# A change to a kernel

A Trainium2 kernel in raw Bass. Each change is traced through the code before it is run; then its result is given, and at the end why.

## The inputs

From the reference program:

~~~python
kernel_name = 'mk_dlrm_tower_d1_rec_r8_60fe41'
~~~

The reference program's inputs, by name, type and shape:

~~~text
dense_ctx: float32 [512, 16]
ids: int32 [512, 32]
tbl_0: float32 [12500, 64]
tbl_1: float32 [12500, 64]
tbl_2: float32 [12500, 64]
tbl_3: float32 [125000, 64]
tbl_4: float32 [1000, 64]
tbl_5: float32 [12500, 64]
tbl_6: float32 [1250, 64]
tbl_7: float32 [1000, 64]
tbl_8: float32 [1250, 64]
tbl_9: float32 [1250, 64]
tbl_10: float32 [12500, 64]
tbl_11: float32 [1000, 64]
tbl_12: float32 [1250, 64]
tbl_13: float32 [125000, 64]
tbl_14: float32 [125000, 64]
tbl_15: float32 [1000, 64]
tbl_16: float32 [1000, 64]
tbl_17: float32 [12500, 64]
tbl_18: float32 [12500, 64]
tbl_19: float32 [1000, 64]
tbl_20: float32 [12500, 64]
tbl_21: float32 [1000, 64]
tbl_22: float32 [1250, 64]
tbl_23: float32 [1000, 64]
tbl_24: float32 [1250, 64]
tbl_25: float32 [1250, 64]
tbl_26: float32 [1250, 64]
tbl_27: float32 [1000, 64]
tbl_28: float32 [1000, 64]
tbl_29: float32 [1250, 64]
tbl_30: float32 [1000, 64]
tbl_31: float32 [1000, 64]
W_top1: float32 [272, 512]
b_top1: float32 [512]
W_top2: float32 [512, 256]
b_top2: float32 [256]
W_top3: float32 [256, 1]
L0_rec_kernel: float32 [64, 496, 64]
L0_rec_W: float32 [256, 496]
L0_rec_b: float32 [256]
~~~

## The kernel

This version passes the check below.

~~~python
from contextlib import ExitStack
import concourse.bass as bass
from concourse import mybir
FIELDS, DIM = 32, 64
PAIRS = FIELDS * (FIELDS - 1) // 2
PAIR_SPLIT = 4
PBLOCK = PAIRS // PAIR_SPLIT
BATCH, ROWS = 512, 128
TILES = BATCH // ROWS
STEPS = TILES // 2
D1, CTX, H1, H2 = 256, 16, 512, 256
ACT_SHARE = 0.42
KCHUNK = 32 * DIM
def first_column(j):
    return (j // 2) * (j // 2 - 1) * DIM if j % 2 == 0 else (j // 2) ** 2 * DIM
KCOLS = first_column(FIELDS + 1)
KCHUNKS = KCOLS // KCHUNK
def cut_units():
    units = []
    for j in range(1, FIELDS):
        parts = 1 if j <= 16 else 2 if j < FIELDS - 2 else 3
        edges = [j * c // parts for c in range(parts + 1)]
        cuts = [(a, b - a) for a, b in zip(edges, edges[1:])]
        units += [(j, i, n, max(1, round(n * ACT_SHARE))) for i, n in cuts]
    return units
UNITS_OF = cut_units()
UNITS = len(UNITS_OF)
SEED = 2 * UNITS
DVE_SUMS = UNITS - 1
T_BUFFERS = 3
PRODUCT_BUFFERS = 6
assert UNITS % T_BUFFERS == 0 and UNITS % PRODUCT_BUFFERS == 0
TAIL_STAGES = 5
TAIL_AFTER = (10, 14, 18, 22, 26)
def starts_pair(u):
    j, i0, *_ = UNITS_OF[u]
    return i0 == 0 and j == max(1, j // 2 * 2)
def last_unit(pair):
    return max(u for u, (j, *_) in enumerate(UNITS_OF) if j // 2 <= pair)
def build(nc, tables, ids, k_cols, w_pairs, b_pairs, ctx_t, w1, b1, w2, b2, w3, y):
    f32, i32 = mybir.dt.float32, mybir.dt.int32
    ALU, ACT, AX = mybir.AluOpType, mybir.ActivationFunctionType, mybir.AxisListType
    ctx = ExitStack()
    with ctx:
        def sb(name, shape, dt=f32):
            return ctx.enter_context(nc.sbuf_tensor(name, shape, dt))
        def sem(name):
            return ctx.enter_context(nc.semaphore(name))
        k_sb = sb("k_sb", [128, KCOLS])
        ids_sb = sb("ids_sb", [ROWS, TILES, FIELDS], i32)
        rows_id = [sb(f"rows_id{h}", [ROWS, FIELDS], i32) for h in range(2)]
        emb = [sb(f"emb{h}", [ROWS, FIELDS * DIM]) for h in range(2)]
        emb_t = [[sb(f"emb_t{s}{p}", [128, ROWS]) for p in range(2)] for s in range(2)]
        product = [sb(f"product{g}", [ROWS, 16, DIM]) for g in range(PRODUCT_BUFFERS)]
        pij = [sb(f"pij{h}", [ROWS, PAIRS]) for h in range(2)]
        pij_t = sb("pij_t", [PBLOCK, PAIR_SPLIT, ROWS])
        z_t = sb("z_t", [128, D1 // 128, ROWS])
        h1_t = sb("h1_t", [128, H1 // 128, ROWS])
        h2_t = sb("h2_t", [128, H2 // 128, ROWS])
        y_row = sb("y_row", [1, ROWS + BATCH])
        ident = sb("ident", [128, 128])
        w_pairs_sb = sb("w_pairs_sb", [PBLOCK, PAIR_SPLIT, D1])
        b_pairs_sb = sb("b_pairs_sb", [128, D1 // 128])
        ctx_sb = sb("ctx_sb", [CTX, ROWS + BATCH])
        w1z_sb = sb("w1z_sb", [128, D1 // 128, H1])
        w1c_sb = sb("w1c_sb", [CTX, H1])
        b1_sb = sb("b1_sb", [128, H1 // 128])
        w2_sb = sb("w2_sb", [128, H1 // 128, H2])
        b2_sb = sb("b2_sb", [128, H2 // 128])
        w3_sb = sb("w3_sb", [128, H2 // 128])
        t_ps = [ctx.enter_context(nc.psum_tensor(f"t_ps{p}", [ROWS, 16, DIM], f32))
                for p in range(T_BUFFERS)]
        emb_ps = ctx.enter_context(nc.psum_tensor("emb_ps", [128, 512], f32))
        tail_ps = ctx.enter_context(nc.psum_tensor("tail_ps", [128, 512], f32))
        ids_loaded = sem("ids_loaded")
        ids_copied = sem("ids_copied")
        gathered = [[sem(f"gathered{h}_{m}") for m in range(FIELDS // 2)] for h in range(2)]
        k_loaded = [sem(f"k_loaded{c}") for c in range(KCHUNKS)]
        weights_loaded = sem("weights_loaded")
        zeroed = sem("zeroed")
        ident_ready = sem("ident_ready")
        emb_in_psum = sem("emb_in_psum")
        emb_t_ready = sem("emb_t_ready")
        t_ready = sem("t_ready")
        product_ready = sem("product_ready")
        act_summed = sem("act_summed")
        dve_summed = sem("dve_summed")
        tail_mm = sem("tail_mm")
        tail_out = sem("tail_out")
        y_stored = sem("y_stored")
        gathers_begun = sem("gathers_begun")
        WEIGHTS = [(w_pairs_sb[:, :, :], w_pairs), (b_pairs_sb[:, :], b_pairs),
                   (w1z_sb[:, :, :], w1[0:D1, :].rearrange("(c p) o -> p c o", p=128)),
                   (ctx_sb[:, :], ctx_t), (w1c_sb[:, :], w1[D1:D1 + CTX, :]), (b1_sb[:, :], b1),
                   (w2_sb[:, :, :], w2.rearrange("(c p) o -> p c o", p=128)),
                   (b2_sb[:, :], b2), (w3_sb[:, :], w3)]
        block = ctx.enter_context(nc.Block())
        @block.sync
        def _(sp):
            sp.dma_start(ids_sb[:, :, :], ids.rearrange("(t b) f -> b t f", b=ROWS)).then_inc(ids_loaded, 16)
            for c in range(KCHUNKS):
                if c >= 1:
                    sp.wait_ge(gathered[0][c - 1], 32)
                sp.dma_start(k_sb[:, c * KCHUNK:(c + 1) * KCHUNK],
                             k_cols[:, c * KCHUNK:(c + 1) * KCHUNK]).then_inc(k_loaded[c], 16)
            for to, of in WEIGHTS:
                sp.dma_start(to, of).then_inc(weights_loaded, 16)
            sp.wait_ge(tail_out, SEED + (TILES + 1) * TAIL_STAGES)
            sp.dma_start(y, y_row[:, ROWS:ROWS + BATCH]).then_inc(y_stored, 16)
            sp.wait_ge(y_stored, 16)
        @block.gpsimd
        def _(pool):
            pool.memset(ident[:, :], 0.0).then_inc(ident_ready, 1)
            pool.wait_ge(ident_ready, 1)
            pool.affine_select(out=ident[:, :], in_=ident[:, :], compare_op=ALU.not_equal, fill=1.0,
                               base=0, pattern=[[-1, 128]], channel_multiplier=1).then_inc(ident_ready, 1)
            pool.wait_ge(ids_loaded, 16)
            with pool.Fori(0, STEPS) as step:
                for h in range(2):
                    pool.wait_ge(product_ready, SEED + (step * 2 + h - 1) * UNITS)
                    pool.tensor_copy(rows_id[h][:, :], ids_sb[:, bass.ds(step * 2 + h, 1), :])\
                        .then_inc(ids_copied, 1)
                    pool.wait_ge(ids_copied, step * 2 + h + 1)
                    pool.sem_inc(gathers_begun, 1)
                    for f in range(FIELDS):
                        pool.indirect_dma_start(
                            emb[h][:, f * DIM:(f + 1) * DIM], None, tables[f],
                            bass.IndirectOffsetOnAxis(rows_id[h][:, f:f + 1], 0),
                        ).then_inc(gathered[h][f // 2], 16)
        @block.tensor
        def _(pe):
            pe.wait_ge(ident_ready, 2)
            pe.wait_ge(zeroed, 5)
            def transpose_fields(step, h, m):
                pe.wait_ge(gathered[h][m], (step + 1) * 32)
                pe.wait_ge(emb_t_ready, SEED + (step * 2 + h) * (FIELDS // 2) + m)
                pe.transpose(emb_ps[:, 0:ROWS], emb[h][:, 2 * m * DIM:(2 * m + 2) * DIM],
                             ident[:, :]).then_inc(emb_in_psum, 1)
            def tail(tile, before, stage):
                pe.wait_ge(tail_out, SEED + tile * TAIL_STAGES + stage)
                if stage == 0:
                    pe.wait_ge(dve_summed, SEED + tile * DVE_SUMS)
                    pe.wait_ge(act_summed, SEED + tile * UNITS)
                    for c in range(PAIR_SPLIT):
                        done = pe.transpose(tail_ps[0:PBLOCK, c * ROWS:(c + 1) * ROWS],
                                            pij[before][:, c * PBLOCK:(c + 1) * PBLOCK], ident[:, :])
                if stage == 1:
                    pe.wait_ge(weights_loaded, 16 * len(WEIGHTS))
                    for o in range(D1 // 128):
                        for c in range(PAIR_SPLIT):
                            done = pe.matmul(tail_ps[:, o * ROWS:(o + 1) * ROWS],
                                             w_pairs_sb[:, c, o * 128:(o + 1) * 128], pij_t[:, c, :],
                                             start=c == 0, stop=c == PAIR_SPLIT - 1)
                if stage == 2:
                    for o in range(H1 // 128):
                        for c in range(D1 // 128):
                            pe.matmul(tail_ps[:, o * ROWS:(o + 1) * ROWS],
                                      w1z_sb[:, c, o * 128:(o + 1) * 128], z_t[:, c, :],
                                      start=c == 0, stop=False)
                        done = pe.matmul(tail_ps[:, o * ROWS:(o + 1) * ROWS],
                                         w1c_sb[:, o * 128:(o + 1) * 128],
                                         ctx_sb[:, bass.ds(tile * ROWS, ROWS)],
                                         start=False, stop=True)
                if stage == 3:
                    for o in range(H2 // 128):
                        for c in range(H1 // 128):
                            done = pe.matmul(tail_ps[:, o * ROWS:(o + 1) * ROWS],
                                             w2_sb[:, c, o * 128:(o + 1) * 128], h1_t[:, c, :],
                                             start=c == 0, stop=c == H1 // 128 - 1)
                if stage == 4:
                    for c in range(H2 // 128):
                        done = pe.matmul(tail_ps[0:1, 0:ROWS], w3_sb[:, c:c + 1], h2_t[:, c, :],
                                         start=c == 0, stop=c == H2 // 128 - 1)
                done.then_inc(tail_mm, 1)
            with pe.Fori(0, STEPS) as step:
                for h in range(2):
                    transpose_fields(step, h, 0)
                    for u, (j, i0, n, _) in enumerate(UNITS_OF):
                        if starts_pair(u):
                            if j // 2 + 1 < FIELDS // 2:
                                transpose_fields(step, h, j // 2 + 1)
                            pe.wait_ge(emb_t_ready, SEED + (step * 2 + h) * (FIELDS // 2) + j // 2 + 1)
                        at = first_column(j) + i0 * DIM
                        for c in range(at // KCHUNK, (at + n * DIM - 1) // KCHUNK + 1):
                            pe.wait_ge(k_loaded[c], 16)
                        pe.wait_ge(product_ready, SEED + (step * 2 + h) * UNITS + u + 1 - T_BUFFERS)
                        for a in range(0, n, 8):
                            w = min(8, n - a)
                            done = pe.matmul(t_ps[u % T_BUFFERS][:, a:a + w, :], emb_t[j // 2 % 2][j % 2][:, :],
                                             k_sb[:, at + a * DIM:at + (a + w) * DIM], start=True, stop=True)
                        done.then_inc(t_ready, 1)
                        if u in TAIL_AFTER:
                            tail(step * 2 + h, 1 - h, TAIL_AFTER.index(u))
            for stage in range(TAIL_STAGES):
                tail(TILES, 1, stage)
        @block.vector
        def _(dve):
            for s in range(2):
                for p in range(2):
                    dve.memset(emb_t[s][p][(1 - p) * DIM:(2 - p) * DIM, :], 0.0).then_inc(zeroed, 1)
            dve.memset(pij[1][:, :], 0.0).then_inc(zeroed, 1)
            def sum_products(step, h, u):
                j, i0, n, by_act = UNITS_OF[u]
                if u == 0:
                    return
                dve.wait_ge(product_ready, SEED + (step * 2 + h) * UNITS + u + 1)
                q = j * (j - 1) // 2 + i0
                dve.tensor_reduce(pij[h][:, q:q + n - by_act],
                                  product[u % PRODUCT_BUFFERS][:, 0:n - by_act, :], AX.X, ALU.add)\
                   .then_inc(dve_summed, 1)
            with dve.Fori(0, STEPS) as step:
                for h in range(2):
                    dve.wait_ge(tail_mm, SEED + (step * 2 + h - 1) * TAIL_STAGES + 1)
                    for u, (j, i0, n, _) in enumerate(UNITS_OF):
                        dve.wait_ge(t_ready, SEED + (step * 2 + h) * UNITS + u + 1)
                        dve.wait_ge(act_summed, SEED + (step * 2 + h) * UNITS + u + 1 - PRODUCT_BUFFERS)
                        before = u - PRODUCT_BUFFERS + (u < PRODUCT_BUFFERS)
                        dve.wait_ge(dve_summed, SEED + (step * 2 + h) * DVE_SUMS + before)
                        dve.tensor_tensor(
                            product[u % PRODUCT_BUFFERS][:, 0:n, :], t_ps[u % T_BUFFERS][:, 0:n, :],
                            emb[h][:, i0 * DIM:(i0 + n) * DIM].rearrange("p (i e) -> p i e", e=DIM),
                            ALU.mult).then_inc(product_ready, 1)
                        if u > 0:
                            sum_products(step, h, u - 1)
                    sum_products(step, h, UNITS - 1)
        @block.scalar
        def _(act):
            for s in (product_ready, act_summed, dve_summed, t_ready, emb_t_ready, tail_mm, tail_out):
                act.nop().then_inc(s, SEED)
            def copy_fields(step, h, m):
                tile = step * 2 + h
                act.wait_ge(emb_in_psum, tile * (FIELDS // 2) + m + 1)
                if m >= 2:
                    act.wait_ge(t_ready, SEED + tile * UNITS + last_unit(m - 2) + 1)
                else:
                    act.wait_ge(t_ready, SEED + (tile - 1) * UNITS + last_unit(m - 2 + FIELDS // 2) + 1)
                act.copy(emb_t[m % 2][0][0:DIM, :], emb_ps[0:DIM, 0:ROWS])
                act.copy(emb_t[m % 2][1][DIM:2 * DIM, :], emb_ps[DIM:2 * DIM, 0:ROWS])\
                   .then_inc(emb_t_ready, 1)
            def sum_products(step, h, u):
                j, i0, n, by_act = UNITS_OF[u]
                act.wait_ge(product_ready, SEED + (step * 2 + h) * UNITS + u + 1)
                q = j * (j - 1) // 2 + i0
                for i in range(n - by_act, n):
                    terms = product[u % PRODUCT_BUFFERS][:, i, :]
                    done = act.activation(terms, terms, ACT.Copy,
                                          accum_out=pij[h][:, q + i:q + i + 1])
                done.then_inc(act_summed, 1)
            def tail(tile, stage):
                act.wait_ge(tail_mm, SEED + tile * TAIL_STAGES + stage + 1)
                if stage == 0:
                    done = act.copy(pij_t[:, :, :].rearrange("q c b -> q (c b)"), tail_ps[0:PBLOCK, :])
                if stage == 1:
                    act.wait_ge(weights_loaded, 16 * len(WEIGHTS))
                    for o in range(D1 // 128):
                        done = act.activation(z_t[:, o, :], tail_ps[:, o * ROWS:(o + 1) * ROWS],
                                              ACT.Identity, bias=b_pairs_sb[:, o:o + 1])
                if stage == 2:
                    for o in range(H1 // 128):
                        done = act.activation(h1_t[:, o, :], tail_ps[:, o * ROWS:(o + 1) * ROWS],
                                              ACT.Relu, bias=b1_sb[:, o:o + 1])
                if stage == 3:
                    for o in range(H2 // 128):
                        done = act.activation(h2_t[:, o, :], tail_ps[:, o * ROWS:(o + 1) * ROWS],
                                              ACT.Relu, bias=b2_sb[:, o:o + 1])
                if stage == 4:
                    done = act.copy(y_row[:, bass.ds(tile * ROWS, ROWS)] if not isinstance(tile, int) else
                                    y_row[:, tile * ROWS:(tile + 1) * ROWS], tail_ps[0:1, 0:ROWS])
                done.then_inc(tail_out, 1)
            with act.Fori(0, STEPS) as step:
                for h in range(2):
                    copy_fields(step, h, 0)
                    for u, (j, i0, n, _) in enumerate(UNITS_OF):
                        if starts_pair(u) and j // 2 + 1 < FIELDS // 2:
                            copy_fields(step, h, j // 2 + 1)
                        sum_products(step, h, u)
                        if u in TAIL_AFTER:
                            tail(step * 2 + h, TAIL_AFTER.index(u))
            for stage in range(TAIL_STAGES):
                tail(TILES, stage)
def kernel(dense_ctx, ids, W_top1, b_top1, W_top2, b_top2, W_top3, L0_rec_kernel, L0_rec_W, L0_rec_b,
           **tbl):
    import numpy as np
    import concourse.bacc as bacc
    from concourse.bass_utils import run_bass_kernel_spmd
    def columns(v):
        return np.ascontiguousarray(np.asarray(v).reshape(-1, 128).T)
    i, j = np.triu_indices(FIELDS, k=1)
    number = {(int(a), int(b)): p for p, (a, b) in enumerate(zip(i, j))}
    order = [number[a, b] for b in range(FIELDS) for a in range(b)]
    kern = np.asarray(L0_rec_kernel)[:, order, :].reshape(DIM, PAIRS * DIM)
    k_cols = np.zeros((128, KCOLS), kern.dtype)
    for f in range(1, FIELDS):
        at, q, half = first_column(f), f * (f - 1) // 2 * DIM, f % 2 * DIM
        k_cols[half:half + DIM, at:at + f * DIM] = kern[:, q:q + f * DIM]
    w_pairs = np.asarray(L0_rec_W)[:, order].T.reshape(PAIR_SPLIT, PBLOCK, D1).transpose(1, 0, 2)
    ctx_t = np.zeros((CTX, ROWS + BATCH), np.asarray(dense_ctx).dtype)
    ctx_t[:, ROWS:] = np.asarray(dense_ctx).T
    arrays = {f"tbl_{f}": np.asarray(tbl[f"tbl_{f}"]) for f in range(FIELDS)}
    arrays |= {
        "ids": np.asarray(ids), "k_cols": k_cols, "w_pairs": np.ascontiguousarray(w_pairs),
        "b_pairs": columns(L0_rec_b), "ctx_t": ctx_t,
        "w1": np.asarray(W_top1), "b1": columns(b_top1), "w2": np.asarray(W_top2),
        "b2": columns(b_top2), "w3": columns(W_top3),
    }
    nc = bacc.Bacc("TRN2", target_bir_lowering=False, num_devices=1)
    given = {name: nc.dram_tensor(name, a.shape, mybir.dt.from_np(a.dtype), kind="ExternalInput").ap()
             for name, a in arrays.items()}
    y = nc.dram_tensor("y", (1, BATCH), mybir.dt.float32, kind="ExternalOutput").ap()
    tables = [given.pop(f"tbl_{f}") for f in range(FIELDS)]
    build(nc, tables, *given.values(), y)
    got = run_bass_kernel_spmd(nc, [arrays], core_ids=[0])
    return got.results[0]["y"].reshape(BATCH, 1)
~~~

## The check

Each version is built for the chip and then run in the instruction-level simulator with its race detector on. The run must end, and the outputs must be finite and agree with the reference within bounds. A version can fail by a data race, a semaphore race, a deadlock, NaN or inf, wrong values, a read of memory that it has not written, or a refusal by the build. The simulator fills memory that was never written with NaN and refuses most reads of bytes that still belong to an earlier tile. The race detector takes semaphore waits and drains, with what follows from them, as order. Queue order serves between TensorE's matmuls and transposes, except in the row-tile case below; on another engine it does not order a compute instruction's write after an earlier compute instruction's read, whatever the distance. It also counts as data races, when nothing orders them, two engines on one PSUM bank and 32-partition quadrant, reads included; two matmuls from different row tiles of one tiling mode into one bank and quadrant; and two Pool instructions in which different Q7 cores both read or both write the same 16 partitions, the cores being counted from each operand's start partition. A wait on an engine's compute instruction covers its earlier compute instructions. Most reads of SBUF or PSUM bytes last written under another tensor's name are refused, padding included.

## Change 1, to the kernel above

~~~diff
--- before.py
+++ after.py
@@ -9,36 +9,67 @@
 TILES = BATCH // ROWS
 STEPS = TILES // 2
 D1, CTX, H1, H2 = 256, 16, 512, 256
+SPLIT_FROM = 20
+PREPS = FIELDS // 2
+WHOLE_PREPS = SPLIT_FROM // 2
+SLOT_PREPS = (PREPS - WHOLE_PREPS) // 2
 ACT_SHARE = 0.42
+POOL_UNITS = (20, 23, 26, 29, 32, 35, 38, 41)
+POOL_LEVELS = (32, 16, 8)
+POOL_LAG = 5
 KCHUNK = 32 * DIM
+RAW_BUFFERS = 3
 def first_column(j):
     return (j // 2) * (j // 2 - 1) * DIM if j % 2 == 0 else (j // 2) ** 2 * DIM
-KCOLS = first_column(FIELDS + 1)
-KCHUNKS = KCOLS // KCHUNK
+def first_split_column(j):
+    return (j * (j - 1) - SPLIT_FROM * (SPLIT_FROM - 1)) // 2 * DIM
+KCOLS = first_column(SPLIT_FROM + 1)
+KCHUNKS = -(-KCOLS // KCHUNK)
+SPLIT_COLS = first_split_column(FIELDS)
 def cut_units():
     units = []
     for j in range(1, FIELDS):
         parts = 1 if j <= 16 else 2 if j < FIELDS - 2 else 3
         edges = [j * c // parts for c in range(parts + 1)]
-        cuts = [(a, b - a) for a, b in zip(edges, edges[1:])]
-        units += [(j, i, n, max(1, round(n * ACT_SHARE))) for i, n in cuts]
+        units += [(j, a, b - a) for a, b in zip(edges, edges[1:])]
     return units
 UNITS_OF = cut_units()
 UNITS = len(UNITS_OF)
 SEED = 2 * UNITS
-DVE_SUMS = UNITS - 1
 T_BUFFERS = 3
 PRODUCT_BUFFERS = 6
 assert UNITS % T_BUFFERS == 0 and UNITS % PRODUCT_BUFFERS == 0
 TAIL_STAGES = 5
 TAIL_AFTER = (10, 14, 18, 22, 26)
-def starts_pair(u):
-    j, i0, *_ = UNITS_OF[u]
-    return i0 == 0 and j == max(1, j // 2 * 2)
-def last_unit(pair):
-    return max(u for u, (j, *_) in enumerate(UNITS_OF) if j // 2 <= pair)
-def build(nc, tables, ids, k_cols, w_pairs, b_pairs, ctx_t, w1, b1, w2, b2, w3, y):
-    f32, i32 = mybir.dt.float32, mybir.dt.int32
+def act_pairs(u):
+    return 0 if u in POOL_UNITS else max(1, round(UNITS_OF[u][2] * ACT_SHARE))
+def sums_behind(u):
+    own = [u - 1] if u > 1 and u - 1 not in POOL_UNITS else []
+    pooled = [u - POOL_LAG] if u - POOL_LAG in POOL_UNITS else []
+    return own + pooled + ([u] if u == UNITS - 1 else [])
+DVE_ORDER = [v for u in range(UNITS) for v in sums_behind(u)]
+ACT_ORDER = [u for u in range(UNITS) if u not in POOL_UNITS]
+assert sorted(DVE_ORDER) == list(range(1, UNITS)) and POOL_LAG < PRODUCT_BUFFERS
+def summed(order, u):
+    if u < 0:
+        return summed(order, u + UNITS) - len(order)
+    while u >= 0 and u not in order:
+        u -= 1
+    return order.index(u) + 1 if u >= 0 else 0
+def prep_begun_by(u):
+    prep = UNITS_OF[u][0] // 2
+    return prep if u == 0 or UNITS_OF[u - 1][0] // 2 != prep else None
+def last_unit(prep):
+    return max(u for u, (j, *_) in enumerate(UNITS_OF) if j // 2 <= prep)
+def slot_free(prep):
+    if prep in (0, 1):
+        return last_unit(WHOLE_PREPS - 2 + prep) + 1 - UNITS
+    if prep in (WHOLE_PREPS, WHOLE_PREPS + 1):
+        return last_unit(PREPS - 2 + prep - WHOLE_PREPS) + 1 - UNITS
+    return last_unit(prep - 2) + 1
+SPLIT_BEFORE = {6 + 2 * (j - SPLIT_FROM): j for j in range(SPLIT_FROM, FIELDS)}
+def build(nc, tables, ids, k_cols, k_twice, w_pairs, b_pairs, ctx_t, w1, b1, w2, b2, w3, y):
+    f32, f32r, i32 = mybir.dt.float32, mybir.dt.float32r, mybir.dt.int32
     ALU, ACT, AX = mybir.AluOpType, mybir.ActivationFunctionType, mybir.AxisListType
     ctx = ExitStack()
     with ctx:
@@ -47,9 +78,12 @@
         def sem(name):
             return ctx.enter_context(nc.semaphore(name))
         k_sb = sb("k_sb", [128, KCOLS])
-        ids_sb = sb("ids_sb", [ROWS, TILES, FIELDS], i32)
+        ids_sb = sb("ids_sb", [ROWS, TILES + 1, FIELDS], i32)
         rows_id = [sb(f"rows_id{h}", [ROWS, FIELDS], i32) for h in range(2)]
         emb = [sb(f"emb{h}", [ROWS, FIELDS * DIM]) for h in range(2)]
+        emb_parts = [[sb(f"emb_parts{s}{p}", [128, 2, ROWS], f32r) for p in range(2)] for s in range(2)]
+        k_raw = [sb(f"k_raw{r}", [128, (FIELDS - 1) * DIM]) for r in range(RAW_BUFFERS)]
+        k_split = sb("k_split", [128, SPLIT_COLS], f32r)
         emb_t = [[sb(f"emb_t{s}{p}", [128, ROWS]) for p in range(2)] for s in range(2)]
         product = [sb(f"product{g}", [ROWS, 16, DIM]) for g in range(PRODUCT_BUFFERS)]
         pij = [sb(f"pij{h}", [ROWS, PAIRS]) for h in range(2)]
@@ -76,11 +110,17 @@
         ids_copied = sem("ids_copied")
         gathered = [[sem(f"gathered{h}_{m}") for m in range(FIELDS // 2)] for h in range(2)]
         k_loaded = [sem(f"k_loaded{c}") for c in range(KCHUNKS)]
+        raw_loaded = [sem(f"raw_loaded{r}") for r in range(RAW_BUFFERS)]
+        k_hi_ready = sem("k_hi_ready")
+        k_split_ready = sem("k_split_ready")
+        emb_hi_ready = sem("emb_hi_ready")
+        pool_added = sem("pool_added")
         weights_loaded = sem("weights_loaded")
         zeroed = sem("zeroed")
         ident_ready = sem("ident_ready")
         emb_in_psum = sem("emb_in_psum")
-        emb_t_ready = sem("emb_t_ready")
+        emb_copied = sem("emb_copied")
+        rows_doubled = [sem(f"rows_doubled{s}") for s in range(2)]
         t_ready = sem("t_ready")
         product_ready = sem("product_ready")
         act_summed = sem("act_summed")
@@ -97,14 +137,30 @@
         block = ctx.enter_context(nc.Block())
         @block.sync
         def _(sp):
-            sp.dma_start(ids_sb[:, :, :], ids.rearrange("(t b) f -> b t f", b=ROWS)).then_inc(ids_loaded, 16)
+            sp.dma_start(ids_sb[:, 0:TILES, :], ids.rearrange("(t b) f -> b t f", b=ROWS)).then_inc(ids_loaded, 16)
             for c in range(KCHUNKS):
                 if c >= 1:
                     sp.wait_ge(gathered[0][c - 1], 32)
-                sp.dma_start(k_sb[:, c * KCHUNK:(c + 1) * KCHUNK],
-                             k_cols[:, c * KCHUNK:(c + 1) * KCHUNK]).then_inc(k_loaded[c], 16)
+                cols = slice(c * KCHUNK, min((c + 1) * KCHUNK, KCOLS))
+                sp.dma_start(k_sb[:, cols], k_cols[:, cols]).then_inc(k_loaded[c], 16)
+            for c, j in enumerate(range(SPLIT_FROM, FIELDS)):
+                if c >= RAW_BUFFERS:
+                    sp.wait_ge(k_split_ready, c - RAW_BUFFERS + 1)
+                at = first_split_column(j)
+                sp.dma_start(k_raw[c % RAW_BUFFERS][:, 0:j * DIM], k_twice[:, at:at + j * DIM])\
+                  .then_inc(raw_loaded[c % RAW_BUFFERS], 16)
             for to, of in WEIGHTS:
                 sp.dma_start(to, of).then_inc(weights_loaded, 16)
+            with sp.Fori(0, STEPS) as step:
+                for h in range(2):
+                    for prep in range(WHOLE_PREPS, PREPS):
+                        slot, before = prep % 2, (prep - WHOLE_PREPS) // 2
+                        sp.wait_ge(emb_copied, SEED + (step * 2 + h) * PREPS + prep + 1)
+                        for p in range(2):
+                            own, other = slice(p * DIM, (p + 1) * DIM), slice((1 - p) * DIM, (2 - p) * DIM)
+                            parts = emb_parts[slot][p]
+                            sp.dma_start(parts[other, :, :].bitcast(f32), parts[own, :, :].bitcast(f32))\
+                              .then_inc(rows_doubled[slot], 16)
             sp.wait_ge(tail_out, SEED + (TILES + 1) * TAIL_STAGES)
             sp.dma_start(y, y_row[:, ROWS:ROWS + BATCH]).then_inc(y_stored, 16)
             sp.wait_ge(y_stored, 16)
@@ -115,32 +171,60 @@
             pool.affine_select(out=ident[:, :], in_=ident[:, :], compare_op=ALU.not_equal, fill=1.0,
                                base=0, pattern=[[-1, 128]], channel_multiplier=1).then_inc(ident_ready, 1)
             pool.wait_ge(ids_loaded, 16)
+            def begin_gathers(step, h):
+                pool.wait_ge(product_ready, SEED + (step * 2 + h - 1) * UNITS)
+                pool.tensor_copy(rows_id[h][:, :], ids_sb[:, bass.ds(step * 2 + h, 1), :]
+                                 if not isinstance(step, int) else ids_sb[:, step * 2 + h, :])\
+                    .then_inc(ids_copied, 1)
+                pool.wait_ge(ids_copied, step * 2 + h + 1)
+                pool.sem_inc(gathers_begun, 1)
+            def gather(h, fields):
+                for f in fields:
+                    pool.indirect_dma_start(
+                        emb[h][:, f * DIM:(f + 1) * DIM], None, tables[f],
+                        bass.IndirectOffsetOnAxis(rows_id[h][:, f:f + 1], 0),
+                    ).then_inc(gathered[h][f // 2], 16)
+            def add_products(step, h, u):
+                tile, n = step * 2 + h, UNITS_OF[u][2]
+                pool.wait_ge(product_ready, SEED + tile * UNITS + u + 1)
+                for c, left in enumerate(POOL_LEVELS):
+                    begun = (tile * len(POOL_UNITS) + POOL_UNITS.index(u)) * len(POOL_LEVELS) + c
+                    terms = product[u % PRODUCT_BUFFERS]
+                    if c > 0:
+                        pool.wait_ge(pool_added, begun)
+                    pool.tensor_tensor(terms[:, 0:n, 0:left], terms[:, 0:n, 0:left],
+                                       terms[:, 0:n, left:2 * left], ALU.add).then_inc(pool_added, 1)
+            begin_gathers(0, 0)
+            gather(0, range(FIELDS))
+            share = FIELDS // len(POOL_UNITS)
             with pool.Fori(0, STEPS) as step:
                 for h in range(2):
-                    pool.wait_ge(product_ready, SEED + (step * 2 + h - 1) * UNITS)
-                    pool.tensor_copy(rows_id[h][:, :], ids_sb[:, bass.ds(step * 2 + h, 1), :])\
-                        .then_inc(ids_copied, 1)
-                    pool.wait_ge(ids_copied, step * 2 + h + 1)
-                    pool.sem_inc(gathers_begun, 1)
-                    for f in range(FIELDS):
-                        pool.indirect_dma_start(
-                            emb[h][:, f * DIM:(f + 1) * DIM], None, tables[f],
-                            bass.IndirectOffsetOnAxis(rows_id[h][:, f:f + 1], 0),
-                        ).then_inc(gathered[h][f // 2], 16)
+                    if h == 0:
+                        begin_gathers(step, 1)
+                        for c, u in enumerate(POOL_UNITS):
+                            gather(1, range(c * share, (c + 1) * share))
+                            add_products(step, h, u)
+                    else:
+                        with pool.If(step < STEPS - 1):
+                            begin_gathers(step + 1, 0)
+                        for c, u in enumerate(POOL_UNITS):
+                            with pool.If(step < STEPS - 1):
+                                gather(0, range(c * share, (c + 1) * share))
+                            add_products(step, h, u)
         @block.tensor
         def _(pe):
             pe.wait_ge(ident_ready, 2)
             pe.wait_ge(zeroed, 5)
-            def transpose_fields(step, h, m):
-                pe.wait_ge(gathered[h][m], (step + 1) * 32)
-                pe.wait_ge(emb_t_ready, SEED + (step * 2 + h) * (FIELDS // 2) + m)
-                pe.transpose(emb_ps[:, 0:ROWS], emb[h][:, 2 * m * DIM:(2 * m + 2) * DIM],
-                             ident[:, :]).then_inc(emb_in_psum, 1)
+            def transpose_rows(step, h, prep):
+                pe.wait_ge(emb_copied, SEED + (step * 2 + h) * PREPS + prep)
+                pe.wait_ge(gathered[h][prep], (step + 1) * 32)
+                rows = emb[h][:, 2 * prep * DIM:(2 * prep + 2) * DIM]
+                pe.transpose(emb_ps[:, 0:ROWS], rows, ident[:, :]).then_inc(emb_in_psum, 1)
             def tail(tile, before, stage):
                 pe.wait_ge(tail_out, SEED + tile * TAIL_STAGES + stage)
                 if stage == 0:
-                    pe.wait_ge(dve_summed, SEED + tile * DVE_SUMS)
-                    pe.wait_ge(act_summed, SEED + tile * UNITS)
+                    pe.wait_ge(dve_summed, SEED + tile * len(DVE_ORDER))
+                    pe.wait_ge(act_summed, SEED + tile * len(ACT_ORDER))
                     for c in range(PAIR_SPLIT):
                         done = pe.transpose(tail_ps[0:PBLOCK, c * ROWS:(c + 1) * ROWS],
                                             pij[before][:, c * PBLOCK:(c + 1) * PBLOCK], ident[:, :])
@@ -174,20 +258,37 @@
                 done.then_inc(tail_mm, 1)
             with pe.Fori(0, STEPS) as step:
                 for h in range(2):
-                    transpose_fields(step, h, 0)
-                    for u, (j, i0, n, _) in enumerate(UNITS_OF):
-                        if starts_pair(u):
-                            if j // 2 + 1 < FIELDS // 2:
-                                transpose_fields(step, h, j // 2 + 1)
-                            pe.wait_ge(emb_t_ready, SEED + (step * 2 + h) * (FIELDS // 2) + j // 2 + 1)
-                        at = first_column(j) + i0 * DIM
-                        for c in range(at // KCHUNK, (at + n * DIM - 1) // KCHUNK + 1):
-                            pe.wait_ge(k_loaded[c], 16)
+                    transpose_rows(step, h, 0)
+                    for u, (j, i0, n) in enumerate(UNITS_OF):
+                        prep = prep_begun_by(u)
+                        if prep is not None:
+                            if prep + 1 < PREPS:
+                                transpose_rows(step, h, prep + 1)
+                            if prep < WHOLE_PREPS:
+                                pe.wait_ge(emb_copied, SEED + (step * 2 + h) * PREPS + prep + 1)
+                            else:
+                                doubled = (step * 2 + h) * SLOT_PREPS + (prep - WHOLE_PREPS) // 2 + 1
+                                pe.wait_ge(rows_doubled[prep % 2], doubled * 32)
                         pe.wait_ge(product_ready, SEED + (step * 2 + h) * UNITS + u + 1 - T_BUFFERS)
-                        for a in range(0, n, 8):
-                            w = min(8, n - a)
-                            done = pe.matmul(t_ps[u % T_BUFFERS][:, a:a + w, :], emb_t[j // 2 % 2][j % 2][:, :],
-                                             k_sb[:, at + a * DIM:at + (a + w) * DIM], start=True, stop=True)
+                        banks = [(a, min(8, n - a)) for a in range(0, n, 8)]
+                        if j < SPLIT_FROM:
+                            at = first_column(j) + i0 * DIM
+                            for c in range(at // KCHUNK, (at + n * DIM - 1) // KCHUNK + 1):
+                                pe.wait_ge(k_loaded[c], 16)
+                            for a, w in banks:
+                                done = pe.matmul(t_ps[u % T_BUFFERS][:, a:a + w, :],
+                                                 emb_t[j // 2 % 2][j % 2][:, :],
+                                                 k_sb[:, at + a * DIM:at + (a + w) * DIM],
+                                                 start=True, stop=True)
+                        else:
+                            at = first_split_column(j) + i0 * DIM
+                            pe.wait_ge(k_split_ready, j - SPLIT_FROM + 1)
+                            for part in range(2):
+                                for a, w in banks:
+                                    done = pe.matmul(t_ps[u % T_BUFFERS][:, a:a + w, :],
+                                                     emb_parts[j // 2 % 2][j % 2][:, part, :],
+                                                     k_split[:, at + a * DIM:at + (a + w) * DIM],
+                                                     start=part == 0, stop=part == 1)
                         done.then_inc(t_ready, 1)
                         if u in TAIL_AFTER:
                             tail(step * 2 + h, 1 - h, TAIL_AFTER.index(u))
@@ -200,51 +301,73 @@
                     dve.memset(emb_t[s][p][(1 - p) * DIM:(2 - p) * DIM, :], 0.0).then_inc(zeroed, 1)
             dve.memset(pij[1][:, :], 0.0).then_inc(zeroed, 1)
             def sum_products(step, h, u):
-                j, i0, n, by_act = UNITS_OF[u]
-                if u == 0:
-                    return
-                dve.wait_ge(product_ready, SEED + (step * 2 + h) * UNITS + u + 1)
+                j, i0, n = UNITS_OF[u]
+                tile, n = step * 2 + h, n - act_pairs(u)
+                terms = product[u % PRODUCT_BUFFERS][:, 0:n, :]
+                if u in POOL_UNITS:
+                    done = (tile * len(POOL_UNITS) + POOL_UNITS.index(u) + 1) * len(POOL_LEVELS)
+                    dve.wait_ge(pool_added, done)
+                    terms = product[u % PRODUCT_BUFFERS][:, 0:n, 0:POOL_LEVELS[-1]]
+                dve.wait_ge(product_ready, SEED + tile * UNITS + u + 1)
                 q = j * (j - 1) // 2 + i0
-                dve.tensor_reduce(pij[h][:, q:q + n - by_act],
-                                  product[u % PRODUCT_BUFFERS][:, 0:n - by_act, :], AX.X, ALU.add)\
-                   .then_inc(dve_summed, 1)
+                dve.tensor_reduce(pij[h][:, q:q + n], terms, AX.X, ALU.add).then_inc(dve_summed, 1)
+            def split_kernel(j):
+                c, at = j - SPLIT_FROM, first_split_column(j)
+                dve.wait_ge(k_hi_ready, c + 1)
+                low = k_split[DIM:2 * DIM, at:at + j * DIM]
+                dve.tensor_tensor(low, k_raw[c % RAW_BUFFERS][DIM:2 * DIM, 0:j * DIM],
+                                  low.bitcast(f32), ALU.subtract).then_inc(k_split_ready, 1)
+            def split_rows(step, h, prep):
+                dve.wait_ge(emb_hi_ready, (step * 2 + h) * (PREPS - WHOLE_PREPS) + prep - WHOLE_PREPS + 1)
+                for p in range(2):
+                    parts, own = emb_parts[prep % 2][p], slice(p * DIM, (p + 1) * DIM)
+                    done = dve.tensor_tensor(parts[own, 1, :], emb_ps[own, 0:ROWS],
+                                             parts[own, 0, :].bitcast(f32), ALU.subtract)
+                done.then_inc(emb_copied, 1)
             with dve.Fori(0, STEPS) as step:
                 for h in range(2):
                     dve.wait_ge(tail_mm, SEED + (step * 2 + h - 1) * TAIL_STAGES + 1)
-                    for u, (j, i0, n, _) in enumerate(UNITS_OF):
-                        dve.wait_ge(t_ready, SEED + (step * 2 + h) * UNITS + u + 1)
-                        dve.wait_ge(act_summed, SEED + (step * 2 + h) * UNITS + u + 1 - PRODUCT_BUFFERS)
-                        before = u - PRODUCT_BUFFERS + (u < PRODUCT_BUFFERS)
-                        dve.wait_ge(dve_summed, SEED + (step * 2 + h) * DVE_SUMS + before)
+                    for u, (j, i0, n) in enumerate(UNITS_OF):
+                        prep = prep_begun_by(u)
+                        if h == 0 and i0 == 0 and j in SPLIT_BEFORE:
+                            with dve.If(step < 1):
+                                split_kernel(SPLIT_BEFORE[j])
+                        if prep is not None and WHOLE_PREPS <= prep + 1 < PREPS:
+                            split_rows(step, h, prep + 1)
+                        tile, before = step * 2 + h, u - PRODUCT_BUFFERS
+                        dve.wait_ge(t_ready, SEED + tile * UNITS + u + 1)
+                        dve.wait_ge(act_summed, SEED + tile * len(ACT_ORDER) + summed(ACT_ORDER, before))
+                        dve.wait_ge(dve_summed, SEED + tile * len(DVE_ORDER) + summed(DVE_ORDER, before))
                         dve.tensor_tensor(
                             product[u % PRODUCT_BUFFERS][:, 0:n, :], t_ps[u % T_BUFFERS][:, 0:n, :],
                             emb[h][:, i0 * DIM:(i0 + n) * DIM].rearrange("p (i e) -> p i e", e=DIM),
                             ALU.mult).then_inc(product_ready, 1)
-                        if u > 0:
-                            sum_products(step, h, u - 1)
-                    sum_products(step, h, UNITS - 1)
+                        for v in sums_behind(u):
+                            sum_products(step, h, v)
         @block.scalar
         def _(act):
-            for s in (product_ready, act_summed, dve_summed, t_ready, emb_t_ready, tail_mm, tail_out):
+            for s in (product_ready, act_summed, dve_summed, t_ready, emb_copied, tail_mm, tail_out):
                 act.nop().then_inc(s, SEED)
-            def copy_fields(step, h, m):
+            def copy_rows(step, h, prep):
                 tile = step * 2 + h
-                act.wait_ge(emb_in_psum, tile * (FIELDS // 2) + m + 1)
-                if m >= 2:
-                    act.wait_ge(t_ready, SEED + tile * UNITS + last_unit(m - 2) + 1)
-                else:
-                    act.wait_ge(t_ready, SEED + (tile - 1) * UNITS + last_unit(m - 2 + FIELDS // 2) + 1)
-                act.copy(emb_t[m % 2][0][0:DIM, :], emb_ps[0:DIM, 0:ROWS])
-                act.copy(emb_t[m % 2][1][DIM:2 * DIM, :], emb_ps[DIM:2 * DIM, 0:ROWS])\
-                   .then_inc(emb_t_ready, 1)
+                act.wait_ge(emb_in_psum, tile * PREPS + prep + 1)
+                act.wait_ge(t_ready, SEED + tile * UNITS + slot_free(prep))
+                for p in range(2):
+                    own = slice(p * DIM, (p + 1) * DIM)
+                    to = emb_t[prep % 2][p][own, :] if prep < WHOLE_PREPS else emb_parts[prep % 2][p][own, 0, :]
+                    done = act.copy(to, emb_ps[own, 0:ROWS])
+                done.then_inc(emb_copied if prep < WHOLE_PREPS else emb_hi_ready, 1)
+            def split_kernel(j):
+                c, at = j - SPLIT_FROM, first_split_column(j)
+                act.wait_ge(raw_loaded[c % RAW_BUFFERS], 16 * (c // RAW_BUFFERS + 1))
+                act.copy(k_split[:, at:at + j * DIM], k_raw[c % RAW_BUFFERS][:, 0:j * DIM]).then_inc(k_hi_ready, 1)
             def sum_products(step, h, u):
-                j, i0, n, by_act = UNITS_OF[u]
+                j, i0, n = UNITS_OF[u]
                 act.wait_ge(product_ready, SEED + (step * 2 + h) * UNITS + u + 1)
                 q = j * (j - 1) // 2 + i0
-                for i in range(n - by_act, n):
+                for i in range(n - act_pairs(u), n):
                     terms = product[u % PRODUCT_BUFFERS][:, i, :]
-                    done = act.activation(terms, terms, ACT.Copy,
-                                          accum_out=pij[h][:, q + i:q + i + 1])
+                    done = act.activation(terms, terms, ACT.Copy, accum_out=pij[h][:, q + i:q + i + 1])
                 done.then_inc(act_summed, 1)
             def tail(tile, stage):
                 act.wait_ge(tail_mm, SEED + tile * TAIL_STAGES + stage + 1)
@@ -269,11 +392,16 @@
                 done.then_inc(tail_out, 1)
             with act.Fori(0, STEPS) as step:
                 for h in range(2):
-                    copy_fields(step, h, 0)
-                    for u, (j, i0, n, _) in enumerate(UNITS_OF):
-                        if starts_pair(u) and j // 2 + 1 < FIELDS // 2:
-                            copy_fields(step, h, j // 2 + 1)
-                        sum_products(step, h, u)
+                    copy_rows(step, h, 0)
+                    for u, (j, i0, n) in enumerate(UNITS_OF):
+                        prep = prep_begun_by(u)
+                        if h == 0 and i0 == 0 and j in SPLIT_BEFORE:
+                            with act.If(step < 1):
+                                split_kernel(SPLIT_BEFORE[j])
+                        if prep is not None and prep + 1 < PREPS:
+                            copy_rows(step, h, prep + 1)
+                        if u not in POOL_UNITS:
+                            sum_products(step, h, u)
                         if u in TAIL_AFTER:
                             tail(step * 2 + h, TAIL_AFTER.index(u))
             for stage in range(TAIL_STAGES):
@@ -290,15 +418,16 @@
     order = [number[a, b] for b in range(FIELDS) for a in range(b)]
     kern = np.asarray(L0_rec_kernel)[:, order, :].reshape(DIM, PAIRS * DIM)
     k_cols = np.zeros((128, KCOLS), kern.dtype)
-    for f in range(1, FIELDS):
+    for f in range(1, SPLIT_FROM):
         at, q, half = first_column(f), f * (f - 1) // 2 * DIM, f % 2 * DIM
         k_cols[half:half + DIM, at:at + f * DIM] = kern[:, q:q + f * DIM]
+    k_twice = np.concatenate([kern[:, SPLIT_FROM * (SPLIT_FROM - 1) // 2 * DIM:]] * 2)
     w_pairs = np.asarray(L0_rec_W)[:, order].T.reshape(PAIR_SPLIT, PBLOCK, D1).transpose(1, 0, 2)
     ctx_t = np.zeros((CTX, ROWS + BATCH), np.asarray(dense_ctx).dtype)
     ctx_t[:, ROWS:] = np.asarray(dense_ctx).T
     arrays = {f"tbl_{f}": np.asarray(tbl[f"tbl_{f}"]) for f in range(FIELDS)}
     arrays |= {
-        "ids": np.asarray(ids), "k_cols": k_cols, "w_pairs": np.ascontiguousarray(w_pairs),
+        "ids": np.asarray(ids), "k_cols": k_cols, "k_twice": k_twice, "w_pairs": np.ascontiguousarray(w_pairs),
         "b_pairs": columns(L0_rec_b), "ctx_t": ctx_t,
         "w1": np.asarray(W_top1), "b1": columns(b_top1), "w2": np.asarray(W_top2),
         "b2": columns(b_top2), "w3": columns(W_top3),
~~~

### Trace

1. Hunks in order.
 - Constants: `SPLIT_FROM`, `POOL_UNITS`, `POOL_LAG`, `RAW_BUFFERS`, column helpers, and the order helpers `sums_behind`, `summed` and `slot_free`.
 - Buffers: `ids_sb` grows to 5 tiles; `emb_parts`, `k_raw[3]` and `k_split` are new; `k_sb` shrinks.
 - Semaphores: `raw_loaded`, `k_hi_ready`, `k_split_ready`, `emb_hi_ready`, `pool_added`, `rows_doubled`; `emb_t_ready` becomes `emb_copied`.
 - SP: ragged `k_sb` chunks, 12 raw loads, from c=3 on behind `k_split_ready`, then weights, then row-doubling DMAs.
 - Pool: gathers one tile ahead, plus tree adds on `product`.
 - PE: float32r two-pass matmuls for j >= 20.
 - DVE: `split_kernel`, `split_rows`, reordered sums.
 - ACT: `copy_rows`, `split_kernel`, skipped Pool units.
 - Host: `k_twice`.

2. Unit numbering. For j = 1..16 there is one part, so u = j - 1 (u 0..15). For j = 17..29 there are two parts, u 16..41. For j = 30 and 31 there are three, u 42..47. `UNITS` = 48, `SEED` = 96. In particular u=14 is j=15 and u=15 is j=16.

3. Space. In bytes per partition: k_sb 25600, ids 640, rows_id 256, emb 16384, emb_parts 4096, k_raw 23808, k_split 78336, emb_t 2048, product 24576, pij 3968, pij_t 2048, z/h1/h2 4096, y_row 2560, ident 512, w_pairs 4096, ctx 2560, w1z 4096, w1c 2048, w2 4096, small biases 40. The total is 205864. The Trainium skill's SBUF page gives about 208 KiB usable. It fits. PSUM stays at 6 + 2 banks.

4. Columns. `KCOLS` = first_column(21) = 100*64 = 6400, giving four chunks, the last 6144:6400. j=19 ends at 5184+1216 = 6400 and j=18 at 5760, so all are inside. `SPLIT_COLS` = 306*64 = 19584, and j=31 ends there. Closed.

5. Pool gathers. Does the prefetch keep its counts? `ids_copied` goes 1 (prologue), 2 for (0,1), 3 for (1,0), 4 for (1,1); each wait `step * 2 + h + 1` names exactly that value. `gathered[0]` gets 32 before the loop and 32 more under `pool.If(step < STEPS - 1)` at step 0, which meets PE's 64 at step 1. The largest symbolic index is (1+1)*2 = 4, inside 5 tiles. Overwriting `emb[0]` for tile 2 waits for product_ready 96+48, all of tile 0. Closed by `pool.wait_ge(product_ready, SEED + (step * 2 + h - 1) * UNITS)`.

6. Pool adds. u=20 uses slot 2: 64 terms to 32, 16, 8, with `pool_added` waits between levels. DVE sums it at u=25 after `dve.wait_ge(pool_added, done)`, count 3 for tile 0. Slot 2 is rewritten at u=26, which waits for `summed(DVE_ORDER, 20)`, a sum issued at u=25. The first wraparound, before=-6, maps to unit 42 minus 47. Closed. All Pool operands are SBUF and start at partition 0.

7. Row preparation. For prep 10, ACT writes the high part and posts `emb_hi_ready`. DVE subtracts from `emb_ps` and posts `emb_copied`, and SP doubles the rows with two DMAs of +16 each. PE waits for `doubled * 32`. Both readers of the `emb_ps` bank are ordered by `emb_hi_ready`, and the next transpose waits on `emb_copied`. The subtract has one PSUM input and one SBUF input, which is legal. The halves are right too: rows 0-63 of `k_split` are high and 64-127 low, while the stationary operand repeats one part in both halves.

8. Raw buffers: can a load overwrite data in use? c=3 refills slot 0 after `sp.wait_ge(k_split_ready, c - RAW_BUFFERS + 1)` = 1, which the DVE subtract posts after waiting on ACT's copy. No data fault. These waits now stand in SP's stream ahead of other transfers, though, so what comes after them matters.

9. SP's order is: ids, four `k_sb` chunks, raw loads c = 0..11, and only then `for to, of in WEIGHTS:`. The raw loop demands k_split_ready >= 1 at c=3, 6 at c=8 and 9 at c=11. No weight DMA starts until `k_split_ready` has reached 9. When are nine splits made? `SPLIT_BEFORE` maps unit field 6 to kernel 20, 8 to 21, 10 to 22, 12 to 23, 14 to 24, 16 to 25, 18 to 26, 20 to 27, 22 to 28. The ninth is made before j=22, at u=26 of tile 0, on both ACT and DVE.

10. Who needs the weights first? `TAIL_AFTER` = (10, 14, 18, 22, 26), so after u=14 of tile 0 PE enters `tail(0, 1, 1)`. Its stage 1 executes `pe.wait_ge(weights_loaded, 16 * len(WEIGHTS))`, i.e. 144. The call is unconditional, in the first tile as well. PE has posted t_ready for u=14 but has issued nothing of u=15.

11. Can ACT go on far enough meanwhile? In tile 0 it performs `split_kernel` before j = 6, 8, 10, 12 and 14: five kernels, 20..24. After `sum_products` for u=14 it calls `tail(step * 2 + h, 1)`, which starts with `act.wait_ge(tail_mm, SEED + tile * TAIL_STAGES + stage + 1)` = 98. Stage 0 brought `tail_mm` only to 97, and 98 needs PE's stage 1. ACT stops before its j=16 split, so `k_hi_ready` stays at 5.

12. DVE reaches u=15 and calls `split_kernel(25)`, c=5, which waits for k_hi_ready >= 6. It stops there with `k_split_ready` = 5. SP has passed c=7 (needs 5) and stands at c=8, which needs 6. The cycle is SP on DVE, DVE on ACT, ACT on PE's `tail_mm`, PE on `weights_loaded`, which SP alone can start.

13. Is there an escape? Tail stage 0 is not blocked: its waits are tail_out 96, dve_summed 96 and act_summed 96, given by the seeds, and `pij[1]` was zeroed. So PE does arrive at stage 1. No other engine issues a weight DMA. Fewer splits than five only stops SP earlier. The old SP stream put the weights behind `gathered` waits alone, which Pool met without PE's help; the raw loop adds the dependency. DMA timing cannot change this, since the weights are never issued.

14. Does an earlier fault come first? The float32r tiles are written by ACT and DVE as float32r, and the doubling DMA bitcasts both sides to float32, so it does not cast. The Trainium skill does not say how the builder treats the bitcast copies, and no printed line shows a refusal. Steps 5 to 8 show no unordered access up to u=14 of tile 0.

15. Weighing: the wait cycle holds on every schedule and is met in tile 0 after unit 14. A build refusal over float32r operands is only a small possibility. The forecast is a deadlock, with PE waiting at `weights_loaded`, ACT at `tail_mm`, DVE at `k_hi_ready` and SP at `k_split_ready`.

Verdict before the run: it deadlocks (chance of passing: 3 in 100).

### Result

The version deadlocked.

~~~text
DeadlockException: Deadlock detected!
simulate(): machine quiescent with 39 timeline(s) still parked — deadlock:
  core 0 I-2140: parked on SemWait { wait: SyncWait { sync_type: semaphore, id: 141, ant_name: Some("k_hi_ready"), wait_mode: sem_ge_imm, wait_value: Some(6), wait_reg: None }, receive_overhead_ns: 7 }
  core 0 I-316: parked on SemWait { wait: SyncWait { sync_type: semaphore, id: 153, ant_name: Some("product_ready"), wait_mode: sem_ge_reg, wait_value: None, wait_reg: Some("Pool_tmp_313") }, receive_overhead_ns: 35 }
  core 0 I-3493: parked on SemWait { wait: SyncWait { sync_type: semaphore, id: 156, ant_name: Some("tail_mm"), wait_mode: sem_ge_reg, wait_value: None, wait_reg: Some("Activation_tmp_3490") }, receive_overhead_ns: 4 }
  core 0 I-74: parked on SemWait { wait: SyncWait { sync_type: semaphore, id: 142, ant_name: Some("k_split_ready"), wait_mode: sem_ge_imm, wait_value: Some(6), wait_reg: None }, receive_overhead_ns: 0 }
  core 0 I-990: parked on SemWait { wait: SyncWait { sync_type: semaphore, id: 145, ant_name: Some("weights_loaded"), wait_mode: sem_ge_imm, wait_value: Some(144), wait_reg: None }, receive_overhead_ns: 29 }
[cut]
~~~

## Trying a fix

Steps 9 to 12 found it: `k_hi_ready` 6, `k_split_ready` 6 and `weights_loaded` 144 are its waits. The weights must precede the raw loads. The same slip follows them: row doubling, needed at unit 22, stands behind c=11, which needs nine splits; only eight precede unit 22.

~~~diff
--- before.py
+++ after.py
@@ -68,5 +68,5 @@
         return last_unit(PREPS - 2 + prep - WHOLE_PREPS) + 1 - UNITS
     return last_unit(prep - 2) + 1
-SPLIT_BEFORE = {6 + 2 * (j - SPLIT_FROM): j for j in range(SPLIT_FROM, FIELDS)}
+SPLIT_BEFORE = {4 + 2 * (j - SPLIT_FROM): j for j in range(SPLIT_FROM, FIELDS)}
 def build(nc, tables, ids, k_cols, k_twice, w_pairs, b_pairs, ctx_t, w1, b1, w2, b2, w3, y):
     f32, f32r, i32 = mybir.dt.float32, mybir.dt.float32r, mybir.dt.int32
@@ -144,4 +144,6 @@
                 cols = slice(c * KCHUNK, min((c + 1) * KCHUNK, KCOLS))
                 sp.dma_start(k_sb[:, cols], k_cols[:, cols]).then_inc(k_loaded[c], 16)
+            for to, of in WEIGHTS:
+                sp.dma_start(to, of).then_inc(weights_loaded, 16)
             for c, j in enumerate(range(SPLIT_FROM, FIELDS)):
                 if c >= RAW_BUFFERS:
@@ -150,6 +152,4 @@
                 sp.dma_start(k_raw[c % RAW_BUFFERS][:, 0:j * DIM], k_twice[:, at:at + j * DIM])\
                   .then_inc(raw_loaded[c % RAW_BUFFERS], 16)
-            for to, of in WEIGHTS:
-                sp.dma_start(to, of).then_inc(weights_loaded, 16)
             with sp.Fori(0, STEPS) as step:
                 for h in range(2):
~~~

The weights now wait only for gathers. With splits starting before j=4, the ninth precedes DVE's `t_ready` wait for unit 22, so SP passes c=11 and doubles the rows of prep 10 before PE must have them. Refill c still needs only split c - 3, made two fields before split c - 2. Buffers and counts stay. The remaining risk lies in paths not yet run: the doubled rows, float32r matmuls, Pool sums and later tiles. Chance of passing: 84 in 100.

The patched version passed the check.

The run confirms that the two edits together pass; the patched version was not run on a chip. The patch cures the fault: the weights are issued without any split. It keeps every part of the change, gives up the raw loads' place ahead of the weights and makes each split two fields earlier. The row-doubling slip is read from the code; no run tested either edit alone.

## Why change 1 failed

The rule comes from the code: a queue stops at an unmet wait, and everything behind it stays unissued, however ready its own data is. It holds for the weights and again for the doubling DMAs, the next transfers in that stream. Before the change, nothing ahead of the weights on SP waited for work that itself needed them. A chip would hang too, since the Trainium skill's hang page names unsatisfiable semaphore waits as a cause; not run there.

The trace in hindsight. The forecast was right. Steps 9 to 12 decided it, and they hold. The value 98 for `tail_mm` is computed, because the message prints only a register there. Recounted and correct: five splits by u=14, nine needed at c=11, 205864 bytes. Step 15 lists four parked engines; the message also shows a wait on `product_ready` with a Pool register, likely the add for u=20, which only follows from the cycle. The trace stopped at the weights and did not ask about the doubling DMAs behind the same loop. The doubt in step 14 over the float32r tiles and bitcast copies is settled as far as build and simulator go: the failing version was built and simulated, and the patched version keeps those lines and passed. That settles nothing about the chip.

To carry over. When new transfers with a buffer-reuse wait are put ahead of other transfers on one issuing queue, count how far the consumers must advance to free the last buffer, and check that none of them needs, itself or through another engine it waits for, any transfer behind the new ones before that point.
